# A change to a kernel

A Trainium2 kernel in raw Bass. Each change is traced through the code before it is run; then its result is given, and at the end why.

## The kernel

This version passes the check below. Parts that the changes do not touch are left out, as marked.

~~~python
from contextlib import ExitStack
import concourse.bass as bass
from concourse import mybir
ALU = mybir.AluOpType
ACT = mybir.ActivationFunctionType
AX = mybir.AxisListType.X
F32 = mybir.dt.float32
BF16 = mybir.dt.bfloat16
I32 = mybir.dt.int32
P = 128
BIG = float(2.0 ** 100)
NO_SCORE = -float(2.0 ** 97)
PAD_DST = 30000
PAD_LO = 200
KT = 4
GE = KT * P
def ds(start, n):
    return bass.ds(start, n)
def loop(eng, lo, hi, step=1):
    return eng.bass.Fori(lo, hi, step, engines=(eng.engine,), hint_back_edge=True)
def wait(eng, sem, value):
    if isinstance(value, int) and value <= 0:
        return
    eng.wait_ge(sem, value)
def wait_pool(pool, tick, sem, value):
    if isinstance(value, int) and value <= 0:
        return
    pool.wait_ge(sem, value)
    pool.sem_inc(tick, 1)
class Chain:
    def __init__(self, eng, sem, tick=None):
        self.eng, self.sem, self.tick, self.base, self.n = eng, sem, tick, 0, 0
    def __call__(self, ins):
        self.n += 1
        ins.then_inc(self.sem, 1)
        self.eng.wait_ge(self.sem, self.base + self.n)
    def mark(self, ins):
        self.n += 1
        ins.then_inc(self.sem, 1)
    def sync(self):
        self.eng.wait_ge(self.sem, self.base + self.n)
    def loop(self, lo, hi, per, body):
        before = self.base + self.n
        with loop(self.eng, lo, hi) as i:
            self.base, self.n = (i - lo) * per + before if lo else i * per + before, 0
            body(i)
            self.eng.sem_inc(self.tick, 1)
            assert self.n == per, (self.n, per)
        self.base, self.n = before + (hi - lo) * per, 0
def pipelined(eng, n, lag, unroll, body):
    assert n % unroll == 0 and lag <= unroll
    for i in range(unroll):
        body(i, i)
    with loop(eng, unroll, n - unroll + 1, unroll) as i0:
        for u in range(unroll):
            body(i0 + u, u)
    for i in range(n, n + lag):
        body(i, i % unroll)
def pipelined_counted(eng, link, n, lag, unroll, body):
    def span(lo, step):
        start = link.base + link.n
        for u in range(unroll):
            body(lo + u, u)
        return link.base + link.n - start
    span(0, 1)
    before = link.base + link.n
    with loop(eng, unroll, n - unroll + 1, unroll) as i0:
        link.base, link.n = (i0 - unroll) * PER_GROUP + before, 0
        for u in range(unroll):
            body(i0 + u, u)
        assert link.n == PER_GROUP * unroll, link.n
    link.base, link.n = before + (n - unroll) * PER_GROUP, 0
    for i in range(n, n + lag):
        body(i, i % unroll)
PER_GROUP = 10
def stages(i, n):
    if not isinstance(i, int):
        return True, True, True
    return i < n, 1 <= i <= n, i >= 2
def gnn_kernel(nc, x, src, dst, typ, relT, fc_w, fc_b, w_ih, w_hh, h_col, h_mat, b_ih, b_hh, out):
    N, C = x.shape
    E = src.shape[0]
    R = relT.shape[1]
    NB = -(-N // P)
    FULL, REST = N // P, N % P
    PS = 125
    ES = E // PS
    assert PS * ES == E and ES % 32 == 0
    NG0 = -(-(E + NB * (GE - 1)) // GE)
    NG = -(-NG0 // 8) * 8
    T1 = NG * KT
    NGD = -(-(-(-E // GE)) // 8) * 8
    GP = NGD // 4
    GLAST = E // GE
    TD = NGD * KT
    W = 128
    ONE, SC = C, C + 1
    FLAT = C * C
    KC = FLAT // P
    RC = 3 * FLAT // 512
    PC = KC // 4
    RING = 4
    AB = 2 * NB + 2
    with ExitStack() as ctx:
        def sb(name, shape, dt=F32):
            return ctx.enter_context(nc.sbuf_tensor(name, shape, dt))
        def sem(name):
            return ctx.enter_context(nc.semaphore(name))
        rec_d = nc.dram_tensor("rec_d", (P * T1, 4), I32).ap()
        tab_d = [nc.dram_tensor(f"tab{h}_d", (NB * P, W), F32).ap() for h in range(2)]
        y_d = nc.dram_tensor("y_d", (NB * P, C), F32).ap()
        gate_d = nc.dram_tensor("gate_d", (2 * RC, 512), F32).ap()
        iota_f = sb("iota_f", [P, 512])
        iota_b = sb("iota_b", [P, 256], BF16)
        ident_f = sb("ident_f", [P, P])
        ident_b = sb("ident_b", [P, P], BF16)
        x0 = sb("x0", [P, NB, C])
        p12 = sb("p12", [P, 2 * R])
        group_block = sb("group_block", [P, NG], I32)
        window0 = sb("window0", [P, NGD], I32)
        n_sweeps = sb("n_sweeps", [P, 1], I32)
# ... lines 122 to 126 left out
        with ExitStack() as ph:
            def sb1(name, shape, dt=F32):
                return ph.enter_context(nc.sbuf_tensor(name, shape, dt))
            def ps1(name, shape, dt=F32):
                return ph.enter_context(nc.psum_tensor(name, shape, dt))
            def sem1(name):
                return ph.enter_context(nc.semaphore(name))
# ... lines 134 to 152 left out
            end_group = sb1("end_group", [P, NB])
            gb = sb1("gb", [P, NG])
            blank = sb1("blank", [P, 32, 4], I32)
            stage_row = sb1("stage_row", [PS, 2, 16], I32)
# ... lines 157 to 182 left out
            grp_rdy, tp_rdy, tp_used, lim_rdy, lim_t = map(sem1, ("grp_rdy", "tp_rdy", "tp_used", "lim_rdy", "lim_t"))
            staged, tick = sem1("staged"), sem1("tick")
            scattered = [sem1(f"scattered{h}") for h in range(2)]
            piece_ld = [sem1(f"piece_ld{i}") for i in range(RING)]
# ... lines 187 to 192 left out
            def _(sp):
                for i, v in enumerate((src, dst, typ)):
                    sp.dma_start(idx_i[:, i, :], v.rearrange("(p t) -> p t", p=PS)).then_inc(idx_ld, 16)
                sp.wait_ge(grp_set, 2)
                for v, t in ((dst, grp_dst), (src, grp_src)):
                    for c in range(4):
                        n = min(GP, GLAST - c * GP)
                        sp.dma_start(t[0:n, c, :], v[c * GP * GE:(c * GP + n) * GE].rearrange("(p e) -> p e", e=GE)
                                     ).then_inc(grp_ld, 16)
                    n = E - GLAST * GE
                    sp.dma_start(t[GLAST - 3 * GP:GLAST - 3 * GP + 1, 3, 0:n],
                                 v[GLAST * GE:E].rearrange("(p e) -> p e", p=1)).then_inc(grp_ld, 16)
                sp.dma_start(h_sb[:], h_col).then_inc(h_ld, 16)
                for m, w in enumerate((w_ih, w_hh)):
                    def pieces(n):
                        for pc in range(PC):
                            wait(sp, piece_used, (m * RC + n) * PC + pc - RING + 1)
                            sp.dma_start(ring[:, pc % RING].rearrange("p q c -> p (q c)"),
                                         w[ds(n, 1), pc].rearrange("a p q c -> (a p) (q c)")).then_inc(piece_ld[pc % RING], 16)
                    if m == 0:
                        pieces(0)
                    with loop(sp, 1 - m, RC) as n:
                        pieces(n)
            @block.gpsimd
            def _(pool):
                pool.iota(iota_i[:], pattern=[[1, 512]], base=0, channel_multiplier=0).then_inc(iota_rdy, 1)
                pool.iota(part_i[:], pattern=[[0, 1]], base=0, channel_multiplier=1).then_inc(iota_rdy, 1)
                pool.memset(grp_dst[:], PAD_DST).then_inc(grp_set, 1)
                pool.memset(grp_src[:], 0).then_inc(grp_set, 1)
                def batch(b, h, first):
                    if not first:
                        wait_pool(pool, tick, scattered[h], b * 256)
                    t0 = b * 32 + h * 16
                    pool.tensor_copy(stage_row[:, h, :], row[:, ds(t0, 16)]).then_inc(staged, 1)
                    pool.tensor_copy(stage_rec[:, h], rec[:, ds(t0, 16), :]).then_inc(staged, 1)
                    wait_pool(pool, tick, staged, b * 4 + h * 2 + 2)
                    for j in range(16):
                        pool.indirect_dma_start(
                            out=rec_d, out_offset=bass.IndirectOffsetOnAxis(ap=stage_row[:, h, j:j + 1], axis=0),
                            in_=stage_rec[:, h, j, :], in_offset=None).then_inc(scattered[h], 16)
                pool.wait_ge(row_rdy, 1)
                pool.wait_ge(rec_rdy, 3)
                pool.wait_ge(blank_st, 16)
                for h in range(2):
                    batch(0, h, True)
                with loop(pool, 1, ES // 32) as b:
                    for h in range(2):
                        batch(b, h, False)
                for h in range(2):
                    pool.wait_ge(scattered[h], ES // 32 * 256)
            @block.scalar
            def _(act):
                act.wait_ge(blank_rdy, 2)
                act.dma_start(rec_d.rearrange("(p t) f -> p t f", p=P).rearrange("p (a b) f -> p a (b f)", b=32),
                              blank[:].rearrange("p b f -> p (b f)").unsqueeze(1).broadcast_to([P, T1 // 32, 128])
                              ).then_inc(blank_st, 16)
                act.wait_ge(x_ld, 1)
                act.dma_start(x0[:, 0:FULL, :], x[0:FULL * P].rearrange("(b p) c -> p b c", p=P)).then_inc(x_ld, 16)
                act.dma_start(x0[0:REST, FULL, :], x[FULL * P:N]).then_inc(x_ld, 16)
                act.wait_ge(idx_ld, 48)
                act.activation(rec[:, :, 1], idx_i[:, 1, :], ACT.Copy).then_inc(rec_rdy, 1)
                act.activation(rec[:, :, 2], idx_i[:, 2, :], ACT.Copy).then_inc(rec_rdy, 1)
                def evacuate(k, s):
                    act.wait_ge(piece_used, (k + 1) * PC)
                    act.activation(gate_row[:, s, :], ps_gate[:, s, :], ACT.Copy).then_inc(gate_cp, 1)
                    act.wait_ge(gate_cp, k + 1)
                    act.dma_start(gate_d[ds(k, 1), :], gate_row[:, s, :]).then_inc(gate_st[s], 16)
                for s in range(2):
                    evacuate(s, s)
                with loop(act, 1, RC) as k2:
                    for s in range(2):
                        act.wait_ge(gate_st[s], k2 * 16)
                        evacuate(k2 * 2 + s, s)
                for s in range(2):
                    act.wait_ge(gate_st[s], RC * 16)
                act.wait_ge(x_ld, 33)
            @block.tensor
            def _(pe):
                pe.wait_ge(const_rdy, 1)
                for i in range(2 * 4 * KT):
                    v, c, k = i // (4 * KT), i // KT % 4, i % KT
                    pe.wait_ge(grp_rdy, v + 1)
                    wait(pe, tp_used, i - 1)
                    pe.transpose(ps_t[:, i % 2, 0:GP], grp_f[:, c, k * P:(k + 1) * P] if v == 0 else
                                 grp_hi[:, c, k * P:(k + 1) * P], ident_f[0:GP, 0:GP]).then_inc(tp_rdy, 1)
                pe.wait_ge(cnt_rdy, 1)
                pe.wait_ge(tp_used, 2 * 4 * KT)
                pe.matmul(ps_small[0:PS, 0, 0:NB], lhsT=tri[0:PS, 0:PS], rhs=counts[:], start=True, stop=True)
                pe.matmul(ps_small[:, 1, 0:NB], lhsT=ones[0:PS, :], rhs=counts[:], start=True, stop=True
                          ).then_inc(pre_rdy, 1)
                pe.wait_ge(h_ld, 16)
                def chunk(k, s):
                    for pc in range(PC):
                        pe.wait_ge(piece_ld[pc % RING], k * (PC // RING * 16) + (pc // RING + 1) * 16)
                        if pc == 0:
                            wait(pe, gate_cp, k - 1)
                        for q in range(4):
                            kc = pc * 4 + q
                            mm = pe.matmul(ps_gate[:, s, :], lhsT=h_sb[:, kc:kc + 1], rhs=ring[:, pc % RING, q, :],
                                           start=(kc == 0), stop=(kc == KC - 1))
                        mm.then_inc(piece_used, 1)
                for s in range(2):
                    chunk(s, s)
                with loop(pe, 2, 2 * RC - 1, 2) as k0:
                    for s in range(2):
                        chunk(k0 + s, s)
                pe.wait_ge(lim_rdy, 1)
                for c in range(4):
                    pe.transpose(ps_t[:, 0, c * GP:(c + 1) * GP], lowest[:, c:c + 1].broadcast_to([GP, P]),
                                 ident_f[0:GP, 0:GP])
                pe.transpose(ps_t[:, 1, 0:GP], span[:].broadcast_to([GP, P]), ident_f[0:GP, 0:GP]).then_inc(lim_t, 1)
                def count(i, j, first=False, last=False):
                    pe.matmul(ps_deg[:, 0:NB], lhsT=lo_hot[:, j, :], rhs=hi_hot[:, j, 0:NB], start=first,
                              stop=last, skip_group_check=True).then_inc(hot_used, 1)
                pe.wait_ge(hot_rdy, 1)
                for j in range(8):
                    pe.wait_ge(hot_rdy, j + 1)
                    count(0, j, first=(j == 0))
                with loop(pe, 8, TD - 15, 8) as t0:
                    for j in range(8):
                        pe.wait_ge(hot_rdy, t0 + j + 1)
                        count(t0, j)
                for j in range(8):
                    pe.wait_ge(hot_rdy, TD - 8 + j + 1)
                    count(0, j, last=(j == 7))
            @block.vector
            def _(dve):
# ... lines 320 to 332 left out
                link(dve.tensor_copy(part_f[:], part_i[:]))
                link.mark(dve.tensor_scalar(ident_f[:], iota_f[:, 0:P], part_f[:], None, ALU.is_equal))
                link.mark(dve.tensor_scalar(ident_b[:], iota_f[:, 0:P], part_f[:], None, ALU.is_equal))
                link(dve.tensor_scalar(tri[:], iota_f[:, 0:P], part_f[:], None, ALU.is_gt))
# ... lines 337 to 379 left out
                def group(b):
                    link(dve.scalar_tensor_tensor(out=gb[:], in0=iota_f[:, 0:NG], scalar=end_group[:, ds(b, 1)],
                                                  in1=gb[:], op0=ALU.is_ge, op1=ALU.add))
                link.loop(0, NB, 1, group)
# ... lines 384 to 426 left out
        with ExitStack() as ph:
            def sb2(name, shape, dt=F32):
                return ph.enter_context(nc.sbuf_tensor(name, shape, dt))
            def sem2(name):
                return ph.enter_context(nc.semaphore(name))
# ... lines 432 to 441 left out
            ps_p = ph.enter_context(nc.psum_tensor("ps_p", [P, 3, 128], F32))
# ... lines 443 to 447 left out
            def _(sp):
                sp.dma_start(rec_e[:].rearrange("p t f -> p (t f)"), rec_d.rearrange("(p t) f -> p (t f)", p=P)
                             ).then_inc(rec_ld, 16)
                sp.dma_start(fcw[:], fc_w).then_inc(fc_ld, 16)
                sp.dma_start(fcb[:], fc_b).then_inc(fc_ld, 16)
                sp.dma_start(rel[:], relT).then_inc(fc_ld, 16)
                gv = gate_d.rearrange("(m k) c -> m (k c)", m=2).rearrange("m (t i o) -> m t i o", t=3, o=C)
                for m, b in enumerate((b_ih, b_hh)):
                    for t in range(3):
                        sp.dma_start(g_sb[:, m, t, :], gv[m, t]).then_inc(ld2, 16)
                    sp.dma_start(b_sb[:, m], b.rearrange("(t i o) -> i t o", t=3, o=C)).then_inc(ld2, 16)
                sp.dma_start(h0[:], h_mat).then_inc(ld2, 16)
            @block.tensor
            def _(pe):
                pe.wait_ge(fc_ld, 48)
                pe.matmul(ps_p[0:C, 0, 0:R], lhsT=fcw[:, 0:C], rhs=rel[:], start=True, stop=True)
                pe.matmul(ps_p[0:C, 1, 0:R], lhsT=fcw[:, C:2 * C], rhs=rel[:], start=True, stop=True)
                pe.matmul(ps_p[C:C + 1, 2, 0:R], lhsT=fcb[:], rhs=rel[:], start=True, stop=True).then_inc(p_rdy, 1)
            @block.vector
            def _(dve):
                link = Chain(dve, dv2)
                dve.wait_ge(p_rdy, 1)
                link(dve.memset(p12[:], 0.0))
                link.mark(dve.tensor_copy(p12[0:C, 0:R], ps_p[0:C, 0, 0:R]))
                link.mark(dve.tensor_copy(p12[0:C, R:2 * R], ps_p[0:C, 1, 0:R]))
                link.mark(dve.tensor_copy(p12[C:C + 1, R:2 * R], ps_p[C:C + 1, 2, 0:R]))
                dve.wait_ge(sq_rdy, 1)
                link(dve.reciprocal(dis[:], dis[:]))
                dve.wait_ge(ld2, 9 * 16)
                link(dve.tensor_tensor(g_sb[:], g_sb[:], b_sb[:], ALU.add))
                dve.tensor_tensor(rz[:], g_sb[:, 0, 0:2, :], g_sb[:, 1, 0:2, :], ALU.add).then_inc(s_rdy, 1)
                dve.wait_ge(rz_rdy, 1)
                link(dve.tensor_tensor(nn[:], rz[:, 0, :], g_sb[:, 1, 2, :], ALU.mult))
                dve.tensor_tensor(nn[:], nn[:], g_sb[:, 0, 2, :], ALU.add).then_inc(n_rdy, 1)
                dve.wait_ge(t_rdy, 1)
                link(dve.tensor_tensor(tmp[:], h0[:], nn[:], ALU.subtract))
                link(dve.tensor_tensor(tmp[:], tmp[:], rz[:, 1, :], ALU.mult))
                link(dve.memset(weight[:], 0.0))
                link(dve.tensor_tensor(weight[0:C, :], tmp[:], nn[:], ALU.add))
                dve.wait_ge(rec_ld, 16)
                link(dve.tensor_copy(lo_e[:], rec_e[:, :, 0]))
                link(dve.tensor_copy(dst_e[:], rec_e[:, :, 1]))
                link(dve.tensor_copy(typ_e[:], rec_e[:, :, 2]))
                link(dve.memset(tab[:], 0.0))
                link(dve.tensor_copy(tab[:, :, 0:C], x0[:]))
                link(dve.memset(tab[:, :, ONE:ONE + 1], 1.0))
            @block.scalar
            def _(act):
                act.activation(dis[:], dis[:], ACT.Sqrt).then_inc(sq_rdy, 1)
                act.wait_ge(s_rdy, 1)
                act.activation(rz[:], rz[:], ACT.Sigmoid).then_inc(rz_rdy, 1)
                act.wait_ge(n_rdy, 1)
                act.activation(nn[:], nn[:], ACT.Tanh).then_inc(t_rdy, 1)
        def project(pe, dve, link, rhs, cols, take, s):
            in_rdy, tt_rdy, tt_cp, pr_rdy, pr_cp, ps_e, ps_a, seven, turned = s
            assert NB % 7 == 0
            def pe_part(b7):
                pe.wait_ge(in_rdy, b7 + 1)
                for j in range(7):
                    mm = pe.transpose(ps_e[:, j, :], seven[:, j, :], ident_f[:])
                mm.then_inc(tt_rdy, 1)
                pe.wait_ge(tt_cp, b7 + 1)
                for j in range(7):
                    mm = pe.matmul(ps_a[:, j, 0:cols], lhsT=turned[:, j, :], rhs=rhs[:, 0:cols], start=True, stop=True)
                mm.then_inc(pr_rdy, 1)
            if pe is not None:
                pe_part(0)
# ... lines 515 to 526 left out
        for hop in range(2):
            with ExitStack() as ph:
                def sbh(name, shape, dt=F32):
                    return ph.enter_context(nc.sbuf_tensor(f"{name}_{hop}", shape, dt))
                def psh(name, shape, dt=F32):
                    return ph.enter_context(nc.psum_tensor(f"{name}_{hop}", shape, dt))
                def semh(name):
                    return ph.enter_context(nc.semaphore(f"{name}_{hop}"))
                acc = sbh("acc", [P, NB, C + 1])
                m_run = sbh("m_run", [P, NB])
                a_split = sbh("a_split", [P, NB, 3, R], BF16)
                st = ph.enter_context(ExitStack())
                a_all = st.enter_context(nc.sbuf_tensor(f"a_all_{hop}", [P, NB, 2 * R], F32))
                seven = st.enter_context(nc.sbuf_tensor(f"seven_{hop}", [P, 7, P], F32))
                turned = st.enter_context(nc.sbuf_tensor(f"turned_{hop}", [P, 7, P], F32))
                ps_e = st.enter_context(nc.psum_tensor(f"ps_e_{hop}", [P, 8, P], F32))
                ps_a = st.enter_context(nc.psum_tensor(f"ps_a_{hop}", [P, 8, P], F32))
                names = ("in_rdy", "tt_rdy", "tt_cp", "pr_rdy", "pr_cp")
                s = (*map(semh, names), ps_e, ps_a, seven, turned)
                tab_rdy, tab_st, dvt = semh("tab_rdy"), semh("tab_st"), semh("dvt")
                with nc.Block() as block:
                    @block.tensor
                    def _(pe):
                        project(pe, None, None, p12, 2 * R, None, s)
                    @block.vector
                    def _(dve):
                        link = Chain(dve, dvt)
                        dve.memset(acc[:], 0.0)
                        dve.memset(m_run[:], NO_SCORE)
                        project(None, dve, link, p12, 2 * R, lambda b7: dve.tensor_scalar(
                            a_all[:, ds(b7 * 7, 7), :], ps_a[:, 0:7, 0:2 * R], 1.0, None, ALU.mult), s)
                        dve.wait_ge(s[4], NB // 7)
                        dve.tensor_copy(tab[:, :, SC:SC + R], a_all[:, :, R:2 * R]).then_inc(tab_rdy, 1)
                        for j in range(3):
                            link(dve.tensor_copy(a_split[:, :, j, :], a_all[:, :, 0:R]))
                            if j < 2:
                                link(dve.tensor_tensor(a_all[:, :, 0:R], a_all[:, :, 0:R], a_split[:, :, j, :],
                                                       ALU.subtract))
                    @block.sync
                    def _(sp):
                        sp.wait_ge(tab_rdy, 1)
                        sp.dma_start(tab_d[hop].rearrange("(b p) w -> p b w", p=P), tab[:]).then_inc(tab_st, 16)
                        sp.wait_ge(tab_st, 16)
                st.close()
                stage_idx = sbh("stage_idx", [P, 2, 16], I32)
                rows = sbh("rows", [P, 4, KT, W])
                hot = sbh("hot", [P, 2, KT, P], BF16)
                hot_t = sbh("hot_t", [P, 2, GE], BF16)
                lower = sbh("lower", [P, 2, GE], BF16)
                picked = sbh("picked", [P, KT, R])
                s_raw = sbh("s_raw", [P, 2, KT])
                score = sbh("score", [P, 2, KT])
                masked = sbh("masked", [P, 2, GE])
                m_group = sbh("m_group", [P, 2])
                m_new = sbh("m_new", [P, 2])
                m_neg = sbh("m_neg", [P, 2])
                m_diff = sbh("m_diff", [P, 2, 2])
                alpha = sbh("alpha", [P, 2, 2])
                prob_t = sbh("prob_t", [P, 2, GE])
                prob = sbh("prob", [P, 2, GE])
                kept = sbh("kept", [P, 2, C + 1])
                inv = sbh("inv", [P, NB])
                sq = sbh("sq", [P, NB, C])
                ps_hot = psh("ps_hot", [P, 2 * GE], BF16)
                ps_x = psh("ps_x", [P, 2, 512])
                ps_s = psh("ps_s", [P, 2, GE])
                ps_p = psh("ps_p", [P, GE])
                ps_g = psh("ps_g", [P, 2, 512])
                (hot_rdy, hot_turned, hot_t_rdy, lower_rdy, x_rdy, score_rdy, s_spread, masked_rdy, exp_rdy, p_turned,
                 prob_rdy, summed, added, staged, tick, dvh, norm_sq, norm_rdy) = map(semh, (
                     "hot_rdy", "hot_turned", "hot_t_rdy", "lower_rdy", "x_rdy", "score_rdy", "s_spread", "masked_rdy",
                     "exp_rdy", "p_turned", "prob_rdy", "summed", "added", "staged", "tick", "dvh", "norm_sq",
                     "norm_rdy"))
                dtick = semh("dtick")
                landed = [semh(f"landed{i}") for i in range(4)]
                with nc.Block() as block:
                    @block.gpsimd
                    def _(pool):
                        def half(it, h):
                            g0 = it * 8 + h * 4
                            wait_pool(pool, tick, summed, g0 - 3)
                            pool.tensor_copy(stage_idx[:, h, :], dst_e[:, ds(g0 * KT, 16)]).then_inc(staged, 1)
                            wait_pool(pool, tick, staged, it * 2 + h + 1)
                            for g in range(4):
                                if g:
                                    wait_pool(pool, tick, summed, g0 + g - 3)
                                for k in range(KT):
                                    j = g * KT + k
                                    pool.indirect_dma_start(
                                        out=rows[:, g, k, :], out_offset=None, in_=tab_d[hop],
                                        in_offset=bass.IndirectOffsetOnAxis(ap=stage_idx[:, h, j:j + 1], axis=0)
                                    ).then_inc(landed[g], 16)
                        for h in range(2):
                            half(0, h)
                        with loop(pool, 1, NG // 8) as it:
                            for h in range(2):
                                half(it, h)
                    @block.tensor
                    def _(pe):
                        def spread(g, p):
                            wait(pe, score_rdy, g + 1)
                            wait(pe, masked_rdy, g - 1)
                            for k in range(KT):
                                mm = pe.transpose(ps_s[:, p, k * P:(k + 1) * P],
                                                  score[:, p, k:k + 1].broadcast_to([P, P]), ident_f[:])
                            mm.then_inc(s_spread, 1)
                        def turn_prob(g, p):
                            wait(pe, exp_rdy, g + 1)
                            wait(pe, prob_rdy, g)
                            for k in range(KT):
                                mm = pe.transpose(ps_p[:, k * P:(k + 1) * P], prob_t[:, p, k * P:(k + 1) * P],
                                                  ident_f[:])
                            mm.then_inc(p_turned, 1)
                        def turn_hot(g, p):
                            wait(pe, hot_rdy, g + 1)
                            wait(pe, lower_rdy, g)
                            for k in range(KT):
                                mm = pe.transpose(ps_hot[:, k * P:(k + 1) * P], hot[:, p, k, :], ident_b[:])
                            mm.then_inc(hot_turned, 1)
                        def scores(g, p, u):
                            bb = pe.value_load(group_block[0:1, ds(g, 1)], min_val=0, max_val=NB - 1)
                            wait(pe, landed[u], (g - u) * 16 + 64)
                            wait(pe, hot_t_rdy, g + 1)
                            wait(pe, score_rdy, g - 1)
                            for k in range(KT):
                                o = ps_x[:, p, k * R:(k + 1) * R]
                                for j in range(3):
                                    pe.matmul(o, lhsT=hot_t[:, p, k * P:(k + 1) * P],
                                              rhs=a_split[:, ds(bb, 1), j, :].rearrange("p a r -> p (a r)"),
                                              start=(j == 0), stop=False)
                                mm = pe.matmul(o, lhsT=ident_f[:], rhs=rows[:, u, k, SC:SC + R], start=False, stop=True)
                            mm.then_inc(x_rdy, 1)
                        def sums(g, p, u):
                            wait(pe, prob_rdy, g + 1)
                            wait(pe, added, g - 1)
                            for k in range(KT):
                                mm = pe.matmul(ps_g[:, p, 0:C + 1], lhsT=prob[:, p, k * P:(k + 1) * P],
                                               rhs=rows[:, u, k, 0:C + 1], start=(k == 0), stop=(k == KT - 1))
                            mm.then_inc(summed, 1)
                        def body(i, u):
                            a, b, c = stages(i, NG)
                            if b:
                                spread(i - 1, (u - 1) % 2)
                            if c:
                                turn_prob(i - 2, u % 2)
                            if a:
                                turn_hot(i, u % 2)
                                scores(i, u % 2, u)
                            if c:
                                sums(i - 2, u % 2, (u - 2) % 4)
                        pipelined(pe, NG, 2, 4, body)
                    @block.scalar
                    def _(act):
                        def body(i, u):
                            a, b, c = stages(i, NG)
                            p = u % 2
                            if c:
                                wait(act, p_turned, i - 1)
                                wait(act, summed, i - 3)
                                act.activation(prob[:, p, :], ps_p[:], ACT.Copy).then_inc(prob_rdy, 1)
                            if a:
                                wait(act, hot_turned, i + 1)
                                wait(act, x_rdy, i - 1)
                                act.activation(hot_t[:, p, :], ps_hot[:, 0:GE], ACT.Copy).then_inc(hot_t_rdy, 1)
                                wait(act, masked_rdy, i - 1)
                                act.activation(lower[:, p, :], ps_hot[:, 0:GE], ACT.Copy, bias=-BIG, scale=BIG
                                               ).then_inc(lower_rdy, 1)
                            if b:
                                q = 1 - p
                                wait(act, masked_rdy, i)
                                wait(act, p_turned, i - 2)
                                act.activation(prob_t[:, q, :], masked[:, q, :], ACT.Exp, bias=m_neg[:, q:q + 1])
                                wait(act, added, i - 2)
                                act.activation(alpha[:, q, :], m_diff[:, q, :], ACT.Exp).then_inc(exp_rdy, 1)
                        pipelined(act, NG, 2, 4, body)
                        act.wait_ge(norm_sq, 1)
                        act.activation(inv[:], inv[:], ACT.Sqrt).then_inc(norm_rdy, 1)
                    @block.vector
                    def _(dve):
                        link = Chain(dve, dvh)
                        def one_hot(i, u):
                            wait(dve, hot_turned, i - 1)
                            for k in range(KT):
                                ins = dve.tensor_scalar(hot[:, u % 2, k, :], iota_b[:, 0:P],
                                                        lo_e[:, ds(i * KT + k, 1)], None, ALU.is_equal)
                            ins.then_inc(hot_rdy, 1)
                        def mask(g, p):
                            bb = dve.value_load(group_block[0:1, ds(g, 1)], min_val=0, max_val=NB - 1)
                            wait(dve, lower_rdy, g + 1)
                            wait(dve, exp_rdy, g - 1)
                            wait(dve, s_spread, g + 1)
                            dve.sem_inc(dtick, 1)
                            link(dve.tensor_tensor_reduce(masked[:, p, :], lower[:, p, :], ps_s[:, p, :], 1.0, -3e38,
                                                          ALU.add, ALU.max, m_group[:, p:p + 1]))
                            link(dve.tensor_tensor(m_new[:, p:p + 1], m_run[:, ds(bb, 1)], m_group[:, p:p + 1], ALU.max))
                            dve.tensor_tensor(m_diff[:, p, 0:1], m_run[:, ds(bb, 1)], m_new[:, p:p + 1], ALU.subtract)
                            dve.tensor_tensor(m_diff[:, p, 1:2], m_group[:, p:p + 1], m_new[:, p:p + 1], ALU.subtract)
                            link(dve.tensor_scalar(m_neg[:, p:p + 1], m_group[:, p:p + 1], -1.0, None, ALU.mult))
                            link(dve.tensor_scalar(m_run[:, ds(bb, 1)], m_new[:, p:p + 1], 1.0, None, ALU.mult))
                            dve.sem_inc(masked_rdy, 1)
                        def combine(g, p):
                            bb = dve.value_load(group_block[0:1, ds(g, 1)], min_val=0, max_val=NB - 1)
                            a = acc[:, ds(bb, 1), :].rearrange("p a c -> p (a c)")
                            wait(dve, summed, g + 1)
                            wait(dve, exp_rdy, g + 1)
                            link(dve.tensor_scalar(kept[:, p, :], a, alpha[:, p, 0:1], None, ALU.mult))
                            link(dve.scalar_tensor_tensor(out=a, in0=ps_g[:, p, 0:C + 1], scalar=alpha[:, p, 1:2],
                                                          in1=kept[:, p, :], op0=ALU.mult, op1=ALU.add))
                            dve.sem_inc(added, 1)
                        def select(g, p):
                            wait(dve, x_rdy, g + 1)
                            for k in range(KT):
                                link.mark(dve.scalar_tensor_tensor(
                                    out=picked[:, k, :], in0=iota_f[:, 0:R], scalar=typ_e[:, ds(g * KT + k, 1)],
                                    in1=ps_x[:, p, k * R:(k + 1) * R], op0=ALU.is_equal, op1=ALU.mult,
                                    accum_out=s_raw[:, p, k:k + 1]))
                            link.sync()
                            wait(dve, s_spread, g - 1)
                            dve.scalar_tensor_tensor(out=score[:, p, :], in0=s_raw[:, p, :], scalar=0.2,
                                                     in1=s_raw[:, p, :], op0=ALU.mult, op1=ALU.max
                                                     ).then_inc(score_rdy, 1)
                        def body(i, u):
                            a, b, c = stages(i, NG)
                            if a:
                                one_hot(i, u)
                            if b:
                                mask(i - 1, (u - 1) % 2)
                            if c:
                                combine(i - 2, u % 2)
                            if a:
                                select(i, u % 2)
                        pipelined_counted(dve, link, NG, 2, 4, body)
                        emb = tab[:, :, 0:C]
                        dve.wait_ge(added, NG)
                        link(dve.tensor_scalar(inv[:], acc[:, :, C], 0.5, None, ALU.max))
                        link(dve.reciprocal(inv[:], inv[:]))
                        link(dve.tensor_tensor(sq[:], acc[:, :, 0:C], inv[:].unsqueeze(2).broadcast_to([P, NB, C]), ALU.mult))
                        link(dve.tensor_tensor(emb, emb, sq[:], ALU.add))
                        link(dve.tensor_tensor(sq[:], emb, emb, ALU.mult))
                        link(dve.tensor_reduce(inv[:], sq[:], AX, ALU.add))
                        dve.tensor_scalar(inv[:], inv[:], 1e-24, None, ALU.max).then_inc(norm_sq, 1)
                        dve.wait_ge(norm_rdy, 1)
                        link(dve.reciprocal(inv[:], inv[:]))
                        link(dve.tensor_tensor(emb, emb, inv[:].unsqueeze(2).broadcast_to([P, NB, C]), ALU.mult))
        with ExitStack() as ph:
            def sbl(name, shape, dt=F32):
                return ph.enter_context(nc.sbuf_tensor(name, shape, dt))
            def psl(name, shape, dt=F32):
                return ph.enter_context(nc.psum_tensor(name, shape, dt))
            def seml(name):
                return ph.enter_context(nc.semaphore(name))
            y = sbl("y", [P, NB, C])
# ... lines 779 to 785 left out
            turned = sbl("turned", [P, 7, P])
            rows = sbl("y_rows", [P, 4, KT, C])
            stage_idx = sbl("stage_src", [P, 2, 16], I32)
            near = sbl("near", [P, 2, KT, 2 * P])
# ... lines 790 to 803 left out
            with ExitStack() as st:
                ps_e = st.enter_context(nc.psum_tensor("ps_e_y", [P, 8, P], F32))
                ps_a = st.enter_context(nc.psum_tensor("ps_a_y", [P, 8, P], F32))
# ... lines 807 to 810 left out
                    def _(dve):
                        link = Chain(dve, dvy)
                        dve.memset(total[:], 0.0)
                        link(dve.tensor_tensor(x0[:], x0[:], tab[:, :, 0:C], ALU.add))
                        layernorm(dve, link, 1)
                        dve.tensor_copy(tab[:, :, 0:C], x0[:]).then_inc(x_set, 1)
                        dve.wait_ge(x_set, 1)
                        project(None, dve, link, weight, C, lambda b7: dve.tensor_scalar(
                            y[:, ds(b7 * 7, 7), :], ps_a[:, 0:7, 0:C], 1.0, None, ALU.mult), s)
                        dve.wait_ge(s[4], NB // 7)
                        link(dve.tensor_tensor(y[:], y[:], dis[:].unsqueeze(2).broadcast_to([P, NB, C]), ALU.mult))
                        dve.sem_inc(y_rdy, 1)
                    @block.scalar
                    def _(act):
                        root(act, 1)
                    @block.tensor
                    def _(pe):
                        pe.wait_ge(x_set, 1)
                        project(pe, None, None, weight, C, None, s)
                    @block.sync
                    def _(sp):
                        sp.wait_ge(y_rdy, 1)
                        sp.dma_start(y_d.rearrange("(b p) w -> p b w", p=P), y[:]).then_inc(y_st, 16)
                        sp.wait_ge(y_st, 16)
            ps_g = psl("ps_gy", [P, 2, 512])
            near_rdy, summed, added, staged, tick, dvl, fin_rdy, out_st = map(seml, (
                "near_rdy", "summed_y", "added_y", "staged_y", "tick_y", "dvl", "fin_rdy", "out_st"))
            landed = [seml(f"landed_y{i}") for i in range(4)]
            dtick_l = seml("dtick_l")
            AHEAD = 4
            with nc.Block() as block:
                @block.gpsimd
                def _(pool):
                    sweeps = pool.value_load(n_sweeps[0:1, 0:1], min_val=1, max_val=NB // 2 + 1)
                    with loop(pool, 0, sweeps) as w:
                        with loop(pool, 0, NGD // 8) as it:
                            for h in range(2):
                                f0 = w * NGD + it * 8 + h * 4
                                wait_pool(pool, tick, summed, f0 - 3 + AHEAD)
                                pool.tensor_copy(stage_idx[:, h, :], src_cols[:, ds(it * 8 + h * 4, 4), :]
                                                 .rearrange("p g k -> p (g k)")).then_inc(staged, 1)
                                wait_pool(pool, tick, staged, w * (NGD // 4) + it * 2 + h + 1)
                                for g in range(4):
                                    if g:
                                        wait_pool(pool, tick, summed, f0 + g - 3 + AHEAD)
                                    for k in range(KT):
                                        j = g * KT + k
                                        pool.indirect_dma_start(
                                            out=rows[:, g, k, :], out_offset=None, in_=y_d,
                                            in_offset=bass.IndirectOffsetOnAxis(ap=stage_idx[:, h, j:j + 1], axis=0)
                                        ).then_inc(landed[g], 16)
                @block.tensor
                def _(pe):
                    pe.sem_inc(summed, AHEAD)
                    sweeps = pe.value_load(n_sweeps[0:1, 0:1], min_val=1, max_val=NB // 2 + 1)
                    with loop(pe, 0, sweeps) as w:
                        with loop(pe, 0, NGD - 3, 4) as i0:
                            for u in range(4):
                                f = w * NGD + i0 + u
                                pe.wait_ge(landed[u], (w * NGD + i0) * 16 + 64)
                                pe.wait_ge(near_rdy, f + 1)
                                pe.wait_ge(added, f - 1 + AHEAD)
                                for j in range(2):
                                    for k in range(KT):
                                        mm = pe.matmul(ps_g[:, u % 2, j * C:(j + 1) * C], lhsT=near[:, u % 2, k, j * P:(j + 1) * P],
                                                       rhs=rows[:, u, k, :], start=(k == 0), stop=(k == KT - 1))
                                mm.then_inc(summed, 1)
                @block.vector
                def _(dve):
                    link = Chain(dve, dvl)
                    dve.sem_inc(added, AHEAD)
                    sweeps = dve.value_load(n_sweeps[0:1, 0:1], min_val=1, max_val=NB // 2 + 1)
                    def windows(i, f, u):
                        dve.wait_ge(summed, f - 1 + AHEAD)
                        for k in range(KT):
                            ins = dve.tensor_scalar(near[:, u % 2, k, :], iota_f[:, 0:2 * P], rel_dst[:, ds(i, 1), k],
                                                    None, ALU.is_equal)
                        ins.then_inc(near_rdy, 1)
                    def add(i, f, w, u):
                        first = dve.value_load(window0[0:1, ds(i, 1)], min_val=0, max_val=NB - 1)
                        t = total[:, ds(first + w * 2, 2), :]
                        dve.wait_ge(summed, f + 1 + AHEAD)
                        dve.wait_ge(added, f + AHEAD)
                        dve.tensor_tensor(t, t, ps_g[:, u % 2, 0:2 * C].rearrange("p (j c) -> p j c", j=2), ALU.add).then_inc(added, 1)
                    with loop(dve, 0, sweeps) as w:
                        f0 = w * NGD
                        windows(0, f0, 0)
                        for u in range(1, 4):
                            windows(u, f0 + u, u)
                            add(u - 1, f0 + u - 1, w, u - 1)
                        with loop(dve, 4, NGD - 3, 4) as i0:
                            for u in range(4):
                                windows(i0 + u, f0 + i0 + u, u)
                                add(i0 + u - 1, f0 + i0 + (u - 1), w, u - 1)
                        add(NGD - 1, f0 + NGD - 1, w, 3)
                        dve.tensor_scalar(rel_dst[:], rel_dst[:], -2.0 * P, None, ALU.add).then_inc(dvl, 1)
                        dve.wait_ge(dvl, w + 1)
                        dve.sem_inc(dtick_l, 1)
                    link.base = sweeps
                    link(dve.tensor_tensor(y[:], y[:], total[:, 0:NB, :], ALU.add))
                    link(dve.tensor_tensor(y[:], y[:], dis[:].unsqueeze(2).broadcast_to([P, NB, C]), ALU.mult))
                    link(dve.tensor_scalar(y[:], y[:], 0.0, None, ALU.max))
                    link(dve.tensor_tensor(x0[:], x0[:], y[:], ALU.add))
                    layernorm(dve, link, 2)
                    dve.sem_inc(fin_rdy, 1)
                @block.scalar
                def _(act):
                    root(act, 2)
                @block.sync
                def _(sp):
                    sp.wait_ge(fin_rdy, 1)
                    sp.dma_start(out[0:FULL * P].rearrange("(b p) c -> p b c", p=P), x0[:, 0:FULL, :]).then_inc(out_st, 16)
                    sp.dma_start(out[FULL * P:N], x0[0:REST, FULL, :]).then_inc(out_st, 16)
                    sp.wait_ge(out_st, 32)
def kernel(**inputs):
# ... lines 926 to 928 left out
    def turned(w):
        r, k = w.shape
        return np.ascontiguousarray(w.reshape(r // 512, 512, k // 512, 4, 128).transpose(0, 2, 4, 3, 1))
    a = {k: np.asarray(v) for k, v in inputs.items()}
    arrays = {
# ... lines 934 to 940 left out
    }
    nc = bacc.Bacc("TRN2", target_bir_lowering=False, num_devices=1)
    args = [nc.dram_tensor(k, v.shape, mybir.dt.from_np(v.dtype), kind="ExternalInput").ap() for k, v in arrays.items()]
    out = nc.dram_tensor("out", a["x"].shape, F32, kind="ExternalOutput").ap()
    gnn_kernel(nc, *args, out)
    r = run_bass_kernel_spmd(nc, [arrays], core_ids=[0])
    return r.results[0]["out"]
~~~

## The check

Each version is built for the chip and then run in the instruction-level simulator with its race detector on. The run must end, and the outputs must be finite and agree with the reference within bounds. A version can fail by a data race, a semaphore race, a deadlock, NaN or inf, wrong values, a read of memory that it has not written, or a refusal by the build. The simulator fills memory that was never written with NaN and refuses most reads of bytes that still belong to an earlier tile.

## Change 1, to the kernel above

~~~diff
--- before.py
+++ after.py
@@ -75,8 +75,8 @@
 PER_GROUP = 10
 def stages(i, n):
     if not isinstance(i, int):
-        return True, True, True
-    return i < n, 1 <= i <= n, i >= 2
+        return True, True, True, True
+    return i < n, 1 <= i <= n, 2 <= i <= n + 1, i >= 3
 def gnn_kernel(nc, x, src, dst, typ, relT, fc_w, fc_b, w_ih, w_hh, h_col, h_mat, b_ih, b_hh, out):
     N, C = x.shape
     E = src.shape[0]
@@ -569,7 +569,7 @@
                         sp.wait_ge(tab_st, 16)
                 st.close()
                 stage_idx = sbh("stage_idx", [P, 2, 16], I32)
-                rows = sbh("rows", [P, 4, KT, W])
+                rows = sbh("rows", [P, 8, KT, W])
                 hot = sbh("hot", [P, 2, KT, P], BF16)
                 hot_t = sbh("hot_t", [P, 2, GE], BF16)
                 lower = sbh("lower", [P, 2, GE], BF16)
@@ -598,24 +598,24 @@
                      "exp_rdy", "p_turned", "prob_rdy", "summed", "added", "staged", "tick", "dvh", "norm_sq",
                      "norm_rdy"))
                 dtick = semh("dtick")
-                landed = [semh(f"landed{i}") for i in range(4)]
+                landed = [semh(f"landed{i}") for i in range(8)]
                 with nc.Block() as block:
                     @block.gpsimd
                     def _(pool):
                         def half(it, h):
                             g0 = it * 8 + h * 4
-                            wait_pool(pool, tick, summed, g0 - 3)
+                            wait_pool(pool, tick, summed, g0 - 7)
                             pool.tensor_copy(stage_idx[:, h, :], dst_e[:, ds(g0 * KT, 16)]).then_inc(staged, 1)
                             wait_pool(pool, tick, staged, it * 2 + h + 1)
                             for g in range(4):
                                 if g:
-                                    wait_pool(pool, tick, summed, g0 + g - 3)
+                                    wait_pool(pool, tick, summed, g0 + g - 7)
                                 for k in range(KT):
                                     j = g * KT + k
                                     pool.indirect_dma_start(
-                                        out=rows[:, g, k, :], out_offset=None, in_=tab_d[hop],
+                                        out=rows[:, h * 4 + g, k, :], out_offset=None, in_=tab_d[hop],
                                         in_offset=bass.IndirectOffsetOnAxis(ap=stage_idx[:, h, j:j + 1], axis=0)
-                                    ).then_inc(landed[g], 16)
+                                    ).then_inc(landed[h * 4 + g], 16)
                         for h in range(2):
                             half(0, h)
                         with loop(pool, 1, NG // 8) as it:
@@ -645,16 +645,16 @@
                             mm.then_inc(hot_turned, 1)
                         def scores(g, p, u):
                             bb = pe.value_load(group_block[0:1, ds(g, 1)], min_val=0, max_val=NB - 1)
-                            wait(pe, landed[u], (g - u) * 16 + 64)
+                            wait(pe, landed[u], (g - u) * 8 + 64)
                             wait(pe, hot_t_rdy, g + 1)
                             wait(pe, score_rdy, g - 1)
                             for k in range(KT):
-                                o = ps_x[:, p, k * R:(k + 1) * R]
                                 for j in range(3):
-                                    pe.matmul(o, lhsT=hot_t[:, p, k * P:(k + 1) * P],
+                                    pe.matmul(ps_x[:, p, k * R:(k + 1) * R], lhsT=hot_t[:, p, k * P:(k + 1) * P],
                                               rhs=a_split[:, ds(bb, 1), j, :].rearrange("p a r -> p (a r)"),
-                                              start=(j == 0), stop=False)
-                                mm = pe.matmul(o, lhsT=ident_f[:], rhs=rows[:, u, k, SC:SC + R], start=False, stop=True)
+                                              start=(k == 0 and j == 0), stop=False, skip_group_check=True)
+                            mm = pe.matmul(ps_x[:, p, 0:KT * R], lhsT=ident_f[:], rhs=rows[:, u, :, SC:SC + R],
+                                           start=False, stop=True, skip_group_check=True)
                             mm.then_inc(x_rdy, 1)
                         def sums(g, p, u):
                             wait(pe, prob_rdy, g + 1)
@@ -664,41 +664,44 @@
                                                rhs=rows[:, u, k, 0:C + 1], start=(k == 0), stop=(k == KT - 1))
                             mm.then_inc(summed, 1)
                         def body(i, u):
-                            a, b, c = stages(i, NG)
+                            _, a, b, c = stages(i, NG)
+                            if a:
+                                turn_hot(i - 1, (u - 1) % 2)
                             if b:
-                                spread(i - 1, (u - 1) % 2)
+                                spread(i - 2, u % 2)
                             if c:
-                                turn_prob(i - 2, u % 2)
+                                turn_prob(i - 3, (u - 3) % 2)
                             if a:
-                                turn_hot(i, u % 2)
-                                scores(i, u % 2, u)
+                                scores(i - 1, (u - 1) % 2, (u - 1) % 8)
                             if c:
-                                sums(i - 2, u % 2, (u - 2) % 4)
-                        pipelined(pe, NG, 2, 4, body)
+                                sums(i - 3, (u - 3) % 2, (u - 3) % 8)
+                        pipelined(pe, NG, 3, 8, body)
                     @block.scalar
                     def _(act):
                         def body(i, u):
-                            a, b, c = stages(i, NG)
-                            p = u % 2
-                            if c:
-                                wait(act, p_turned, i - 1)
-                                wait(act, summed, i - 3)
-                                act.activation(prob[:, p, :], ps_p[:], ACT.Copy).then_inc(prob_rdy, 1)
+                            _, a, b, c = stages(i, NG)
+                            p = (u - 1) % 2
                             if a:
-                                wait(act, hot_turned, i + 1)
-                                wait(act, x_rdy, i - 1)
+                                g = i - 1
+                                wait(act, hot_turned, g + 1)
+                                wait(act, x_rdy, g - 1)
                                 act.activation(hot_t[:, p, :], ps_hot[:, 0:GE], ACT.Copy).then_inc(hot_t_rdy, 1)
-                                wait(act, masked_rdy, i - 1)
+                                wait(act, masked_rdy, g - 1)
                                 act.activation(lower[:, p, :], ps_hot[:, 0:GE], ACT.Copy, bias=-BIG, scale=BIG
                                                ).then_inc(lower_rdy, 1)
+                            if c:
+                                g = i - 3
+                                wait(act, p_turned, g + 1)
+                                wait(act, summed, g - 1)
+                                act.activation(prob[:, p, :], ps_p[:], ACT.Copy).then_inc(prob_rdy, 1)
                             if b:
-                                q = 1 - p
-                                wait(act, masked_rdy, i)
-                                wait(act, p_turned, i - 2)
+                                g, q = i - 2, 1 - p
+                                wait(act, masked_rdy, g + 1)
+                                wait(act, p_turned, g - 1)
                                 act.activation(prob_t[:, q, :], masked[:, q, :], ACT.Exp, bias=m_neg[:, q:q + 1])
-                                wait(act, added, i - 2)
+                                wait(act, added, g - 1)
                                 act.activation(alpha[:, q, :], m_diff[:, q, :], ACT.Exp).then_inc(exp_rdy, 1)
-                        pipelined(act, NG, 2, 4, body)
+                        pipelined(act, NG, 3, 8, body)
                         act.wait_ge(norm_sq, 1)
                         act.activation(inv[:], inv[:], ACT.Sqrt).then_inc(norm_rdy, 1)
                     @block.vector
@@ -746,16 +749,16 @@
                                                      in1=s_raw[:, p, :], op0=ALU.mult, op1=ALU.max
                                                      ).then_inc(score_rdy, 1)
                         def body(i, u):
-                            a, b, c = stages(i, NG)
+                            z, a, b, c = stages(i, NG)
+                            if b:
+                                mask(i - 2, u % 2)
+                            if z:
+                                one_hot(i, u)
                             if a:
-                                one_hot(i, u)
-                            if b:
-                                mask(i - 1, (u - 1) % 2)
+                                select(i - 1, (u - 1) % 2)
                             if c:
-                                combine(i - 2, u % 2)
-                            if a:
-                                select(i, u % 2)
-                        pipelined_counted(dve, link, NG, 2, 4, body)
+                                combine(i - 3, (u - 3) % 2)
+                        pipelined_counted(dve, link, NG, 3, 8, body)
                         emb = tab[:, :, 0:C]
                         dve.wait_ge(added, NG)
                         link(dve.tensor_scalar(inv[:], acc[:, :, C], 0.5, None, ALU.max))
~~~

### Trace

1. Hunks in order.
- `stages` returns four flags; for integers they are z: i<n, a: 1..n, b: 2..n+1, c: i>=3.
- `rows` grows from 4 to 8 slots of [KT, W] fp32, 8 KiB more per partition.
- `landed` has 8 semaphores per hop.
- Pool: both `summed` waits go from -3 to -7, and slot and semaphore index become `h * 4 + g`. `stage_idx` stays [P, 2, 16].
- `scores`: the landed factor is 8. One start per bank of `ps_x`, then one wide identity matmul over KT*R columns.
- PE body: order is turn_hot(i-1), spread(i-2), turn_prob(i-3), scores(i-1), sums(i-3); lag 3, unroll 8.
- ACT body: hot_t/lower(i-1), prob(i-3), exp(i-2).
- DVE body: mask(i-2), one_hot(i), select(i-1), combine(i-3).

2. Stages and counts. NG is a multiple of 8. The prologue runs i=0..7, the loop starts at 8 and its last trip at NG-8, and the epilogue runs NG, NG+1, NG+2 with u=0,1,2. At NG: a, b, c. At NG+1: b, c. At NG+2: c only. Every stage thus reaches group NG-1. `assert n % unroll == 0 and lag <= unroll` holds with 3 and 8.

3. Is `PER_GROUP = 10` still right? mask links 4, combine 2, select marks 4, so a steady body gives 10 and a loop trip 80. The prologue gives 0, 4, 8 and then 10 for each remaining body, and `span` reads the real count. After the loop the base is `before + (n - unroll) * PER_GROUP`. Consistent.

4. Landed values. Each group adds four DMAs of 16, so 64 per slot use. Group 0: 64. Group 8: (8-0)*8+64 = 128. In a loop trip at u=0, g=i0-1 and slot 7 give (i0-8)*8+64; for i0=8 that is 64, the first fill of slot 7. The last group, slot 7, needs (NG-8)*8+64 = 8*NG, which is NG/8 fills of 64. Each is exact. A refill of the slot waits until `summed` covers group g-8, so increments of two generations cannot mix.

5. Rows slots. Group 8 writes slot 0 after `summed` >= 1, when sums(0) is complete. Group 11 writes slot 3 after `summed` >= 4. sums reads slot (u-3)%8: at i=3 slot 0, at i0=8 group 5 slot 5. The readers match the writers.

6. Could the three engines deadlock? Take body i with i-1 finished. turn_hot(i-1) needs hot_rdy i (DVE body i-1) and lower_rdy i-1 (ACT body i-1). spread(i-2) needs score_rdy i-1, from select in DVE body i-1. turn_prob(i-3) needs exp_rdy i-2, from ACT body i-1. ACT then gets hot_turned i and supplies hot_t_rdy i, so scores can run; p_turned i-2 releases prob and then sums. mask(i-2) needs s_spread i-1, already issued before scores, and it releases exp(i-2). select gets x_rdy i and combine gets summed i-2. No cycle appears. Pool: the sums of group g-8 needs only rows through group g-6, so slots do not block it.

7. Two-slot buffers. hot(g) waits for hot_turned g-1, which frees g-2. hot_t(g) waits x_rdy g-1. lower(g) waits masked_rdy g-1. prob(g) waits summed g-1; prob_t(g) waits p_turned g-1; alpha(g) waits added g-1. masked, m_neg and m_diff wait exp_rdy g-1. score(g) waits s_spread g-1. The parities p=(u-1)%2 for i-1 and i-3, and q=1-p for i-2, agree with the u%2 forms on PE and DVE.

8. PSUM sharing. `ps_hot` is single: turn_hot(g) waits lower_rdy g, after both ACT reads of group g-1. `ps_p` is single: turn_prob(g) waits prob_rdy g. `ps_s`, `ps_x` and `ps_g` put each parity in its own 2 KiB bank and are reused only after masked_rdy, score_rdy and added of g-2. No bank conflict results.

9. Accumulation in `ps_x`. For k=0, j=0 the start clears the bits of the bank over four quadrants. For k=1, j=0 columns R..2R have clear bits, so that matmul overwrites; j=1,2 add. The Trainium skill's PSUM page gives exactly this form for several groups in one bank. The wide identity matmul then adds at every column with its bit set. Its moving operand [P, 4, R] steps W inside a partition and its order k, r equals the output order; KT*R must be at most 512, as the old `ps_x` slices already required. The output is written as a flat [P, 4R]; element counts agree, so nothing printed refuses it.

10. Space: 8 KiB growth; NB and R are not printed, so no total can be formed. Four more semaphores are small growth as well.

11. What about the index buffer, which the diff leaves at two halves? `pool.tensor_copy(stage_idx[:, h, :], ...)` at g0 rewrites the indices of groups g0-8..g0-5. Before, `summed >= g0-3` meant sums through g0-4, so all four groups had landed. Now the guard is `summed >= g0-7`.

12. By numbers: it=1, h=0, g0=8, wait `summed` >= 1. On PE, sums(0) is in body 3 after scores(2), so landed[0], landed[1] and landed[2] have been waited for. Group 3 is not covered: landed[3] is first waited for in body 4, after sums(0). Its four gathers use `stage_idx[:, 0, 12:16]`, the very columns that the copy now writes. For it=1, h=1, g0=12, `summed` >= 5 covers landed through group 6, and group 7's columns are exposed alike. Waits inside the preceding half reach only `summed` g0-8, lower still.

13. Does Pool order close that gap? The gathers are software-generated DMAs. The Trainium skill's GPSIMD page says consecutive Pool instructions are not a barrier between the Q7 cores, and that a pair of cores builds descriptors. The other cores could overwrite the index partitions while that pair still reads indices. No semaphore orders group 3's index reads before the write; `staged` orders only the copy before later gathers. This is a write after an unfinished read on every trip from it=1. One reservation stays: a detector that counts the index read as finished in Pool program order would not report it.

14. Weighing: pipeline order, counts, slots and PSUM groups hold. The unguarded access is the rewrite of `stage_idx[:, h, 12:16]` against the gathers of group g0-5, met early in hop 0. Values may well still be right, since those gathers were issued long before, so a race report is likelier than wrong numbers. The forecast is a data race on the index staging, with a pass possible if index reads are taken as done at issue.

Verdict before the run: it fails with a data race (chance of passing: 42 in 100).

### Result

The version failed with a data race.

~~~text
RaceCondition: Single-core race (core 0)
WRITE(stage_idx_0) without proper synchronization with prior op READ(stage_idx_0) that updates landed3_0 to 16, but this WRITE only waited on landed3_0 >= 0.
Prior Instruction I-1527 :  PL DMACopy out=[dt.float32@rows_0_set+1536:[[4096, 128], [1, 128]]] in=[dt.float32@tab0_d_set:[[128, 6272], [1, 128]], dt.int32@stage_idx_0_set+12:[[32, 128], [1, 1]], R[Pool_last_index_1525]] queue=qPoolDynamic mode=Copy oob_is_err=True cce_op=AluOpType.bypass single_packet=False ant_dge_precooked=False  update:S[landed3_0]+=16
Current Instruction I-1600 :  PL TensorCopy out=[dt.int32@stage_idx_0_set:[[32, 128], [1, 16]]] in=[dt.int32@dst_e_set:R[Pool_tmp_1605][[1760, 128], [1, 16]]]  update:S[staged_0]++1
~~~

## Trying a fix

Steps 12 and 13 found it: the prior read is group 3's gather through `stage_idx[:, 0, 12:13]`, raising `landed3_0` to 16, and the write is the `TensorCopy` at `g0` = 8. Pool must await the last group's full count, `it * 64` on `landed[h * 4 + 3]`, before rewriting the half.

~~~diff
--- before.py
+++ after.py
@@ -606,4 +606,5 @@
                             g0 = it * 8 + h * 4
                             wait_pool(pool, tick, summed, g0 - 7)
+                            wait_pool(pool, tick, landed[h * 4 + 3], it * 64)
                             pool.tensor_copy(stage_idx[:, h, :], dst_e[:, ds(g0 * KT, 16)]).then_inc(staged, 1)
                             wait_pool(pool, tick, staged, it * 2 + h + 1)
~~~

At `it` = 1 the wait asks for 64, exactly the four gathers of group 3 or 7; later trips add 64 each. `summed` already covers the half's first three groups. Further increments of that semaphore are issued by Pool after this wait, so none can be mistaken for counted ones. The awaited gathers are already issued, so no cycle forms. What remains is a second fault behind the first, such as the wide matmul into `ps_x` or the reordered pipeline. Chance of passing: 87 in 100.

The patched version passed the check.

The run confirms that full completion of the half's last group, `it * 64` on `landed[h * 4 + 3]`, together with the `summed` wait for its first three groups, orders every index read before the rewrite, in both halves; the patched version was not run on a chip. The patch supplies the wait that the message found missing. The index copy now waits for group g0-5 to land, while all eight row slots stay. No other printed place needs the mend.

## Why change 1 failed

The deciding rule fits the message: the read of an index column counts as open until the gather's own increment is known to have landed, for instance by a wait for it, directly or through another engine. In the passing kernel `g0 - 3` gave `summed` >= 5 at g0=8. PE reaches that only after scores(6), which covers `landed[3]`.

Harm on a chip is unclear. The Trainium skill's tensor engine page makes each Q7 core strict FIFO, and its GPSIMD page completes an instruction only when all eight cores are done. The `staged` wait of the h=1 copy lies between group 3's gathers and the rewrite, which suggests that the indices were already consumed.

The trace in hindsight. Steps 11 and 12 decided it, and they hold: the columns that they single out, 12:16, include the one that the message names. Recounted: 64 and 128 for `landed`, 80 links per loop trip, 8 KiB growth and `summed` >= 5 for h=1.

Step 13 passed over one fact. It says "The other cores could overwrite the index partitions", but the h=1 copy and its `staged` wait stand between group 3's gathers and the rewrite, so that chip scenario is doubtful. Its doubt about a detector that takes index reads as finished in Pool order is settled: this one does not. The pass of the patched version supports steps 2 to 10 in the simulator only.

To carry over. When a ring of gathered rows is deepened and its reuse wait relaxed, recount separately each index buffer whose depth stayed the same. Check that the waits before the rewrite, the relaxed one or another beside it, together still imply completion of every gather that reads the half being rewritten.
